# A change to a kernel

A Trainium2 kernel in raw Bass. Each change is traced through the code before it is run; then its result is given, and at the end why.

## The inputs

From the reference program:

~~~python
kernel_name = 'mk_adaln_d2_jaxref_r4_bd8e20'
~~~

The reference program's inputs, by name, type and shape:

~~~text
L0_attn_x: float32 [4, 1024, 256]
L0_attn_Wq: float32 [256, 256]
L0_attn_bq: float32 [256]
L0_attn_Wk: float32 [256, 256]
L0_attn_bk: float32 [256]
L0_attn_Wv: float32 [256, 256]
L0_attn_bv: float32 [256]
L0_attn_Wbeta: float32 [16, 256]
L0_attn_bbeta: float32 [16]
L0_attn_Wo: float32 [256, 256]
L0_attn_bo: float32 [256]
L0_attn_wq_conv: float32 [256, 4]
L0_attn_bq_conv: float32 [256]
L0_attn_wk_conv: float32 [256, 4]
L0_attn_bk_conv: float32 [256]
L0_attn_wv_conv: float32 [256, 4]
L0_attn_bv_conv: float32 [256]
L0_attn_norm_w: float32 [16]
L0_ffn_router_w: float32 [256, 16]
L0_ffn_wg_r: float32 [16, 256, 64]
L0_ffn_wu_r: float32 [16, 256, 64]
L0_ffn_wd_r: float32 [16, 64, 256]
L0_ffn_wg_s: float32 [2, 256, 128]
L0_ffn_wu_s: float32 [2, 256, 128]
L0_ffn_wd_s: float32 [2, 128, 256]
L0_c: float32 [4, 256]
L0_wmod: float32 [256, 1536]
L1_attn_W_in: float32 [256, 256]
L1_attn_b_in: float32 [256]
L1_attn_W_qkva: float32 [2048, 256]
L1_attn_b_qkva: float32 [2048]
L1_attn_W_y: float32 [256, 512]
L1_attn_b_y: float32 [256]
L1_attn_W_out: float32 [256, 256]
L1_attn_b_out: float32 [256]
L1_attn_h0_re: float32 [8, 32, 32]
L1_attn_h0_im: float32 [8, 32, 32]
L1_ffn_uzman_embeddings: float32 [8, 256]
L1_ffn_W1: float32 [8, 256, 1024]
L1_ffn_b1: float32 [8, 1024]
L1_ffn_W2: float32 [8, 1024, 256]
L1_ffn_b2: float32 [8, 256]
L1_ffn_onbellek_durumu: float32 [8]
L1_c: float32 [4, 256]
L1_wmod: float32 [256, 1536]
~~~

## The kernel

This version passes the check below. Parts that the changes do not touch are left out, as marked.

~~~python
from contextlib import ExitStack
import numpy as np
import concourse.bass as bass
from concourse import mybir
F32 = mybir.dt.float32
I32 = mybir.dt.int32
U32 = mybir.dt.uint32
ALU = mybir.AluOpType
ACT = mybir.ActivationFunctionType
AX = mybir.AxisListType
P = 128
B, L, D = 4, 1024, 256
KC = D // P
SEG = 128
NSEG = L // SEG
NT = B * SEG
H0, HD0, TAPS = 16, 16, 4
PAST = TAPS - 1
HC = P // HD0
E0, MID0, SHARED0 = 16, 64, 256
TILES0 = (E0 * MID0 + SHARED0) // P
SHARED_TILES = SHARED0 // P
ROUTED0 = TILES0 - SHARED_TILES
DOWN0 = [(0, 4), (4, 8), (8, 10)]
H1, HD1 = 8, 32
HG = 2
HP = 4
LEVELS = 7
INNER = 5
STEPS = LEVELS + 1
BLK = 32
E1, MID1 = 8, 1024
HT1 = MID1 // P
T1 = 2 * P
REGION = B * L + T1
TILES1 = (2 * B * L + E1 * (T1 - 1)) // T1
SLOT = 1024
SLOTS = 5
UP0_AT, DOWN0_AT = 0, TILES0 // 2
V_AT = DOWN0_AT + len(DOWN0)
QKA_AT = V_AT + 1
Y_AT = QKA_AT + 3
EXPERT_AT = Y_AT + 1
EXPERT_LOADS = [(w, e, half) for e in range(E1) for w in range(2) for half in range(2)]
LOADS = EXPERT_AT + len(EXPERT_LOADS)
STRIDE = 4096
CH = 32
ARENA = 22528
NCH = SEG // CH
SUB_STEPS = (1, 11, 14, 17, 19, 21, 22, 23, 24, 29)
GRAM_BANKS = [(4, 5, 0, 1), (2, 3, 6, 7)]
COLS = {}
def column_layout():
    at = 0
    for name, n in (("bqkv", 6), ("bqkv_conv", 6), ("w_conv", 24), ("norm_w", 1), ("bbeta", 1),
                    ("b_in", 2), ("b_qka", 12), ("b_y", 2), ("b1", E1 * HT1)):
        COLS[name] = (at, n)
        at += n
    return at
NCOLS = column_layout()
CONSTS = {}
def const_layout():
    at = 0
    for name, n in (("ident", P), ("ones16", P), ("ones", P), ("head_of", HP), ("rev16", 16), ("rev8", 8),
                    ("up8", 8), ("masks", LEVELS * 64), ("sel", ROUTED0 * P)):
        CONSTS[name] = (at, n)
        at += n
    return at
NCONST = const_layout()
ROWS = {"bo": (0, D), "b_out": (D, D), "b_v": (2 * D, 512), "cache": (2 * D + 512, E1)}
NROWS = 2 * D + 512 + E1
class Signal:
    def __init__(self, handle, stride):
        self.handle, self.stride, self.count = handle, stride, 0
def build(nc, ins, out):
    with ExitStack() as ctx:
        def sb(name, shape, dt=F32):
            return ctx.enter_context(nc.sbuf_tensor(name, shape, dt))
# ... lines 79 to 94 left out
        before = sb("before", [P, P])
# ... lines 96 to 107 left out
        def col(name, i=0):
            return cols[:, COLS[name][0] + i:COLS[name][0] + i + 1]
        def const(name):
            a, n = CONSTS[name]
            if a > CONSTS["masks"][0]:
                a -= LEVELS * 64
            return consts[:, a:a + n]
        def row(name):
            a, n = ROWS[name]
            return rows[:, a:a + n]
        ident = const("ident")
        sel = const("sel")[0:E0].rearrange("p (c j) -> p c j", c=ROUTED0)
        X = sb("X", [P, B, D])
# ... lines 121 to 130 left out
        VK = sb("VK", [P, 2, B, D])
        Kp = sb("Kp", [P, KC, B, P])
        NA = sb("NA", [P, 2, H0, B, CH])
# ... lines 134 to 143 left out
        def carve(offset, shape):
            n = int(np.prod(shape[1:]))
            flat = arena[0:shape[0], offset:offset + n]
            assert offset + n <= ARENA, (offset, n)
            names = "abcdef"[:len(shape) - 1]
            view = flat if len(shape) == 2 else flat.rearrange(
                f"p ({' '.join(names)}) -> p {' '.join(names)}",
                **{k: v for k, v in zip(names, shape[1:])})
            return view, offset + n
# ... lines 153 to 163 left out
        Nsub, _ = carve(14000, [P, 2, CH, CH])
        sub_prod, _ = carve(16048, [P, 2, CH * CH])
        XX, _ = carve(14000, [P, 2, NCH, H0, HD0])
        WT, _ = carve(16048, [P, KC, NCH, SEG])
        Zc, _ = carve(17072, [P, KC, NCH, P])
        Osq, _ = carve(18096, [P, KC, B, HC, HD0])
        Usub, _ = carve(20480, [P, 2, CH, CH])
# ... lines 171 to 188 left out
        def level_table(hg, lev, r=slice(0, 2)):
            n = NT >> lev
            return TTs[hg][:, r] if lev == 0 else wide_T[:, r, NT - 2 * n:NT - n]
# ... lines 192 to 218 left out
        bank = [ctx.enter_context(nc.psum_tensor(f"bank{i}", [P, 512], F32)) for i in range(8)]
        signals = []
        def signal(name, stride=STRIDE):
            s = Signal(ctx.enter_context(nc.semaphore(name)), stride)
            signals.append(s)
            return s
# ... lines 225 to 234 left out
        passed = signal("passed")
        x_in = signal("x_in", 16)
        x_next_in = signal("x_next_in", 32)
        x_out = signal("x_out", 16)
        ring_in = [signal(f"ring_in{i}", 16 * len(range(i, EXPERT_AT, SLOTS))) for i in range(SLOTS)]
        h_out = signal("h_out", 16 * 2 * B)
        n_out = signal("n_out", 16)
        n_in = signal("n_in", 16 * 2)
        u_out = signal("u_out", 16)
        u_in = signal("u_in", 16 * NCH)
        dve_step = signal("dve_step")
        ln_var_ok = signal("ln_var_ok")
        xn_ok = signal("xn_ok")
        px_free = signal("px_free")
        conv_ok = signal("conv_ok")
        kp_ok = signal("kp_ok")
        na_ok = signal("na_ok")
        sub_ok = signal("sub_ok")
        z_ok = signal("z_ok")
        s_ok = signal("s_ok")
        o_var = signal("o_var")
        on_ok = signal("on_ok")
        logit_sub = signal("logit_sub")
        comb_ok = signal("comb_ok")
        comb_copied = signal("comb_copied")
        hid0_ok = signal("hid0_ok")
        res_taken = signal("res_taken")
        x_done = signal("x_done")
        mag_ok = signal("mag_ok")
        k_neg = signal("k_neg")
        v3_ok = signal("v3_ok")
        a_ok = signal("a_ok")
        q_ready = signal("q_ready")
        masked = signal("masked")
        state_ok = signal("state_ok")
        hsq_ok = signal("hsq_ok")
        rt_var = signal("rt_var")
# ... lines 272 to 332 left out
        zeroed = signal("zeroed")
# ... lines 334 to 353 left out
        def up(s, who=None):
            s.count += 1
            if who is not None:
                last[who] = s
            return s.handle, 1
        def up16(s):
            s.count += 16
            return s.handle, 16
        def top_up(eng, mine):
            for s in mine:
                assert s.count <= s.stride
                if s.count < s.stride:
                    eng.sem_inc(s.handle, s.stride - s.count)
                s.count = 0
        def turns(eng, turn):
            turn(-1, False, True)
            with eng.Fori(0, NSEG - 1) as seg:
                turn(seg, True, True)
            turn(NSEG - 1, True, False)
        n_d = nc.dram_tensor("n_d", (NCH, CH, H0 * B, CH), F32, kind="Internal").ap()
        u_d = nc.dram_tensor("u_d", (2, H0 * B, 2, CH, CH), F32, kind="Internal").ap()
        h_d = nc.dram_tensor("h_d", (E1 * REGION + T1, D), F32, kind="Internal").ap()
        y_d = nc.dram_tensor("y_d", (TILES1 * T1, D), F32, kind="Internal").ap()
        x_d = nc.dram_tensor("x_d", (NSEG, P, B, D), F32, kind="Internal").ap()
# ... lines 378 to 380 left out
        TABLES = [(w_qkv, "w_qkv"), (w_beta, "w_beta"), (w_o, "w_o"), (w_router, "w_router"), (w_in, "w_in"),
# ... lines 382 to 389 left out
        def _(sp):
# ... lines 391 to 399 left out
            for g in range(HG):
                for b in range(B):
                    sp.dma_start(H3[:, g, b, 1:3], ins["h0"][:, g]).then_inc(tables_in.handle, 16)
            def turn(seg, rest, nxt):
                def at(s, k):
                    return s.handle, (seg + 1) * s.stride + k
                sp.wait_ge(started.handle, (seg + 1) * 4 + 4)
                sp.sem_inc(seg_open.handle, 1)
                def load_next():
                    src = x_seg[bass.ds(seg + 2, 1)] if rest else x_seg[1:2]
                    sp.dma_start(X_next, src.rearrange("a p b d -> (a p) b d")).then_inc(*up16(x_next_in))
                if not rest:
                    sp.dma_start(X_next, x_seg[0:1].rearrange("a p b d -> (a p) b d")).then_inc(*up16(x_next_in))
                    sp.wait_ge(*at(xn_ok, 1))
                    load_next()
                def load(n):
# ... lines 416 to 430 left out
                if rest:
                    here = x_seg[bass.ds(seg, 1)] if nxt else x_seg[NSEG - 1:NSEG]
                    sp.wait_ge(x_out.handle, (seg + 1) * x_out.stride)
                    sp.dma_start(X[:, :, :], here.rearrange("a p b d -> (a p) b d")).then_inc(*up16(x_in))
                    for n in range(SLOTS):
                        load(n)
                if nxt:
                    sp.wait_ge(*at(na_ok, 16))
                    sp.dma_start(n_d.rearrange("c s g t -> (c s) (g t)"),
                                 NA[:, 0].rearrange("p h b t -> p (h b t)")).then_inc(*up16(n_out))
                    sp.wait_ge(*at(n_out, 16))
                    for half in range(2):
                        src = n_d[2 * half:2 * half + 2].rearrange("c s g t -> g (c s) t")
                        sp.dma_start(Nsub[64 * half:64 * half + 64].rearrange("p c s t -> p (c s) t"), src)\
                            .then_inc(*up16(n_in))
                if rest:
                    for n in range(SLOTS, EXPERT_AT):
                        load(n)
                if nxt:
                    sp.wait_ge(*at(sub_ok, 1))
                    sp.dma_start(u_d.rearrange("a g c s t -> (a g) (c s t)"),
                                 Usub.rearrange("p c s t -> p (c s t)")).then_inc(*up16(u_out))
                    sp.wait_ge(*at(u_out, 16))
                    for c in range(NCH):
# ... lines 455 to 470 left out
            TURNS = NSEG + 1
# ... lines 472 to 477 left out
            def load_w1(i):
                e = sp.value_load(plan_i[0:1, 0, i:i + 1], min_val=0, max_val=E1 - 1)
                both = ins["w_ring"][bass.ds(e * 4 + EXPERT_AT, 2)]
                sp.dma_start(w1[:, i % 2], both.rearrange("n p c -> p n c")).then_inc(*up16(w1_in[i % 2]))
                sp.dma_start(b1[:, i % 2], ins["cols"][:, bass.ds(e * HT1 + COLS["b1"][0], HT1)])\
                    .then_inc(*up16(w1_in[i % 2]))
            def load_w2(i):
                e = sp.value_load(plan_i[0:1, 0, i:i + 1], min_val=0, max_val=E1 - 1)
                both = ins["w_ring"][bass.ds(e * 4 + EXPERT_AT + 2, 2)]
                sp.dma_start(w2[:, i % 2], both.rearrange("n p c -> p n c")).then_inc(*up16(w2_in[i % 2]))
                sp.dma_start(b2[:, i % 2], ins["b2"][bass.ds(e, 1)].rearrange("a d -> (a d)").partition_broadcast(P))\
                    .then_inc(*up16(w2_in[i % 2]))
            def load_rows(i):
                r = sp.value_load(plan_i[0:1, 1, i:i + 1], min_val=0, max_val=E1 * REGION)
                sp.dma_start(h_rows[:, i % 2], h_d[bass.ds(r, T1)].rearrange("(j p) d -> p j d", p=P))\
                    .then_inc(*up16(rows_in[i % 2]))
            def store_rows(i):
                sp.dma_start(y_d[i * T1:(i + 1) * T1].rearrange("(j p) d -> p j d", p=P), y_rows[:, i % 2])\
                    .then_inc(*up16(y_out[i % 2]))
# ... lines 497 to 528 left out
        def _(act):
            me = "act"
            NTAB = 16 * (len(TABLES) + 6 + HG * B)
# ... lines 532 to 538 left out
            def turn(seg, rest, nxt):
                def at(s, k):
                    return s.handle, (seg + 1) * s.stride + k
                def settle():
                    s = last[me]
                    act.wait_ge(s.handle, (seg + 1) * s.stride + s.count)
                act.wait_ge(seg_open.handle, seg + 2)
                def norm_root(n):
                    act.wait_ge(*at(ln_var_ok, n + 1))
                    act.activation(ln_std[:, :], ln_var[:, :], ACT.Sqrt).then_inc(*up(ln_root, me))
                def norm_modulate(n, blk, which):
                    act.wait_ge(*at(ln_tr, n + 1))
                    for k in range(KC):
                        for b in range(B):
                            ins_ = act.activation(hT[:, k, b, :], bank[k][:, b * SEG:(b + 1) * SEG], ACT.Identity,
                                                  bias=shift_scale[:, blk, which, k, b:b + 1],
                                                  scale=shift_scale[:, blk, which + 1, k, b:b + 1])
                    ins_.then_inc(*up(hT_ok, me))
                def layer_norm(n, blk, which):
                    norm_root(n)
                    norm_modulate(n, blk, which)
                def delta_state():
                    act.wait_ge(*at(tx_mm, 1))
                    for j in range(NCH):
                        act.activation(XX[:, :, j].rearrange("p x h e -> p h x e"),
                                       bank[4 + j][:, :].rearrange("p (h x e) -> p h x e", h=H0, x=2), ACT.Copy)\
                            .then_inc(*up(xx_ok, me))
                    for k in range(KC):
                        act.wait_ge(*at(wt_mm, k + 1))
                        act.activation(WT[:, k].rearrange("p j t -> p (j t)"), bank[6 + k][:, :], ACT.Copy)\
                            .then_inc(*up(wt_ok, me))
                def delta_out():
                    act.wait_ge(*at(az_mm, 1))
                    for k in range(KC):
                        act.activation(Osq[:, k].rearrange("p b h e -> p (b h e)"), bank[4 + k][:, :], ACT.Square)\
                            .then_inc(*up(o_sq, me))
                    act.wait_ge(*at(o_var, 1))
                    act.activation(o_sum[:, 2], o_sum[:, 1], ACT.Sqrt).then_inc(*up(root, me))
                    for k in range(KC):
                        act.wait_ge(*at(ot_mm, k + 1))
                        act.activation(oT[:, k].rearrange("p b t -> p (b t)"), bank[2 + k][:, :], ACT.Copy)\
                            .then_inc(*up(ot_ok, me))
                if rest:
                    norm_root(0)
                if nxt:
# ... lines 584 to 597 left out
                    for z, src in enumerate((Kc, Qc[:, :, :, :])):
                        act.wait_ge(*at(conv_ok, z + 1))
                        for k in range(KC):
                            act.activation(sq[:, z, k], src[:, k], ACT.Square).then_inc(*up(sq_ok, me))
# ... lines 602 to 624 left out
                if rest:
# ... lines 626 to 639 left out
                    def mag_sqrt(hg):
                        act.wait_ge(*at(mag_ok, hg + 1))
                        act.activation(t2[:, 0], t1[:, 0], ACT.Sqrt).then_inc(*up(mag_root, me))
# ... lines 643 to 673 left out
                    for hg in range(HG):
                        act.wait_ge(*at(zeroed, 2))
                        for h in range(HP):
                            for r in range(2):
                                act.activation(Hx[32 * h:32 * h + 32, :, r, h],
                                               H3[32 * h:32 * h + 32, hg, :, 1 - r:3 - r]
                                               .rearrange("p b r e -> p b (r e)"), ACT.Copy)\
                                   .then_inc(*up(hx_ok, me))
                        act.wait_ge(*at(zeroed, 3))
                        lay_far(hg)
                        if hg + 1 < HG:
# ... lines 685 to 732 left out
        def _(dve):
            me = "dve"
            NTAB = 16 * (len(TABLES) + 6 + HG * B)
            steps = [0]
            def once(ins_):
                steps[0] += 1
                ins_.then_inc(mod_rows_taken.handle, 1)
                dve.wait_ge(mod_rows_taken.handle, steps[0])
# ... lines 741 to 752 left out
            dve.tensor_tensor(c_wide, c_wide, silu_c[:, :, :, :].rearrange("p a k b -> p (a k b)").unsqueeze(2)
                              .to_broadcast([P, 2 * KC * B, P]), ALU.mult).then_inc(emb_sq.handle, 1)
            dve.wait_ge(mod_cols.handle, 1)
            once(dve.tensor_copy(shift_scale[:, :, :, :, :].rearrange("p a w k b -> p (a w k b)"), bank[0][:, 0:64]))
# ... lines 757 to 793 left out
            def turn(seg, rest, nxt):
                def at(s, k):
                    return s.handle, (seg + 1) * s.stride + k
                def settle():
                    s = last[me]
                    dve.wait_ge(s.handle, (seg + 1) * s.stride + s.count)
                def step(ins_):
                    ins_.then_inc(*up(dve_step, me))
                    settle()
                def norm_sums(n, rows_=X):
# ... lines 804 to 813 left out
                    step(ins_)
                    dve.tensor_scalar(ln_var[:, :], ln_mv[:, :, 1], 1e-5, None, ALU.add).then_inc(*up(ln_var_ok, me))
                def norm_rows(n, rows_=X):
                    dve.wait_ge(*at(ln_root, n + 1))
                    step(dve.reciprocal(ln_rstd[:, :], ln_std[:, :]))
                    for b in range(B):
                        ins_ = dve.tensor_scalar(xn[:, b, :], rows_[:, b, :], ln_mv[:, b, 0:1], ln_rstd[:, b:b + 1],
                                                 ALU.subtract, ALU.mult)
                    ins_.then_inc(*up(xn_ok, me))
                def layer_norm(n, rows_=X):
                    norm_sums(n, rows_)
                    norm_rows(n, rows_)
                def residual(n, banks, blk, which, bias):
                    for j in range(2):
                        two = slice(2 * j, 2 * j + 2)
                        dve.wait_ge(*at(res, 2 * n + j + 1))
                        y = bank[banks[j]][:, :].rearrange("p (b d) -> p b d", b=2)
                        g = gates[:, blk, which, two]
                        if bias is None:
                            step(dve.tensor_tensor(xn[:, two], y, g, ALU.mult))
                        else:
                            step(dve.tensor_tensor(xn[:, two], y, row(bias).unsqueeze(1).to_broadcast([P, 2, D]),
                                                   ALU.add))
                            step(dve.tensor_tensor(xn[:, two], xn[:, two], g, ALU.mult))
                        dve.tensor_tensor(X[:, two], X[:, two], xn[:, two], ALU.add).then_inc(*up(x_done, me))
                dve.wait_ge(seg_open.handle, seg + 2)
                def flat4(v):
                    return v.rearrange("p k b h -> p (k b h)")
                def substitute(first, end):
                    for t in range(first, end):
                        part = sub_prod[:, :, 0:t * t].rearrange("p c (j s) -> p c j s", s=t)
                        step(dve.tensor_tensor(part, Usub[:, :, 0:t, 0:t],
                                               Nsub[:, :, t, 0:t].unsqueeze(2).to_broadcast([P, 2, t, t]), ALU.mult))
                        step(dve.tensor_reduce(Usub[:, :, 0:t, t], part, AX.X, ALU.add))
                def chunk(c):
                    q = slice(CH * c, CH * c + CH)
                    for k in range(KC):
                        dve.wait_ge(*at(ws_mm, KC * c + k + 1))
                        dve.tensor_tensor(Zc[q, k].rearrange("p j (h e) -> p j h e", e=HD0),
                                          XX[q, 0, :, k * HC:(k + 1) * HC],
                                          bank[2 + k][q, :].rearrange("p (j h e) -> p j h e", j=NCH, e=HD0), ALU.subtract)\
                           .then_inc(*up(z_ok, me))
                    for k in range(KC):
                        dve.wait_ge(*at(su_mm, KC * c + k + 1))
                        step(dve.tensor_tensor(S_add[:, k], bank[6 + k][:, :].rearrange("p (b j) -> p b j", b=B),
                                               const("ones16").unsqueeze(1).to_broadcast([P, B, P]), ALU.mult))
                        dve.tensor_tensor(S0[:, k], S0[:, k], S_add[:, k], ALU.add).then_inc(*up(s_ok, me))
                def delta_out():
                    dve.wait_ge(*at(o_sq, KC))
                    rq = flat4(norms[:, 1])
                    total, var, root_, f = [flat4(o_sum[:, i]) for i in range(4)]
                    step(dve.tensor_reduce(total, Osq.rearrange("p k b h e -> p (k b h) e"), AX.X, ALU.add))
                    step(dve.tensor_tensor(f, rq, rq, ALU.mult))
                    step(dve.tensor_tensor(total, total, f, ALU.mult))
                    dve.tensor_scalar(var, total, 1.0 / HD0, 1e-6, ALU.mult, ALU.add).then_inc(*up(o_var, me))
                    dve.wait_ge(*at(root, 2))
                    step(dve.reciprocal(f, root_))
                    step(dve.tensor_tensor(f, f, rq, ALU.mult))
                    for k in range(KC):
                        dve.tensor_tensor(On[:, k].rearrange("p b h e -> p (b h) e"),
                                          bank[4 + k][:, :].rearrange("p (g e) -> p g e", e=HD0),
                                          o_sum[:, 3, k].rearrange("p b h -> p (b h)").unsqueeze(2)
                                          .to_broadcast([P, B * HC, HD0]), ALU.mult).then_inc(*up(on_ok, me))
                if nxt:
                    if not rest:
# ... lines 879 to 883 left out
                if nxt:
                    for z in range(3):
# ... lines 886 to 888 left out
                        for i in range(TAPS):
                            for k in range(KC):
# ... lines 891 to 896 left out
                                else:
                                    dve.wait_ge(*at(dve_step, dve_step.count - 1))
                                    ins_ = dve.scalar_tensor_tensor(y, PX[:, k, :, i:i + SEG], col("w_conv", 4 * n + i),
                                                                    y, ALU.mult, ALU.add)
                                ins_.then_inc(*up(dve_step, me))
                        settle()
                        for k in range(KC):
                            n = z * KC + k
                            dve.tensor_copy(past[:, n], PX[:, k, :, SEG:]).then_inc(*up(px_free, me))
                        dve.sem_inc(*up(conv_ok))
                    dve.wait_ge(*at(root, 1))
# ... lines 908 to 916 left out
                    for k in range(KC):
                        dve.tensor_tensor(Kp[:, k].rearrange("p b (h d) -> p b h d", d=HD0),
                                          VK[:, 1, :, k * P:(k + 1) * P].rearrange("p b (h d) -> p b h d", d=HD0),
                                          beta_n[:, k].unsqueeze(3).to_broadcast([P, B, HC, HD0]), ALU.mult)\
                           .then_inc(*up(kp_ok, me))
                    for k in range(KC):
                        for g in range(4):
                            dve.wait_ge(*at(gram_mm, k + 1))
                            for x in range(2):
                                dve.tensor_tensor(NA[:, x, k * HC + 2 * g:k * HC + 2 * g + 2],
                                                  bank[GRAM_BANKS[k][g]][:, :]
                                                  .rearrange("p (b x e t) -> p x e b t", b=B, x=2, e=2)[:, x],
                                                  causal[:, x].unsqueeze(1).unsqueeze(1).to_broadcast([P, 2, B, CH]), ALU.mult)\
                                   .then_inc(*up(na_ok, me))
                if rest:
                    def wide(v, n):
                        return v.unsqueeze(2).to_broadcast([P, B, n])
                    def pick(best, hot, scores, tie, rev, s1, s2, m):
                        n = rev.shape[-1]
                        step(dve.tensor_reduce(best, scores, AX.X, ALU.max))
                        step(dve.tensor_tensor(s1, scores, wide(best, n), ALU.is_equal))
                        if tie is not None:
                            step(dve.tensor_scalar(s1, s1, 1e30, -1e30, ALU.mult, ALU.add))
                            step(dve.tensor_tensor(s1, s1, tie, ALU.add))
                            step(dve.tensor_reduce(m, s1, AX.X, ALU.max))
                            step(dve.tensor_tensor(s1, s1, wide(m, n), ALU.is_equal))
                        step(dve.tensor_tensor(s2, s1, rev.unsqueeze(1).to_broadcast([P, B, n]), ALU.mult))
                        step(dve.tensor_reduce(m, s2, AX.X, ALU.max))
                        step(dve.tensor_tensor(hot, s2, wide(m, n), ALU.is_equal))
                    def hidden_tile(i):
                        h = hid0[:, i].rearrange("p b t -> p (b t)")
                        dve.wait_ge(*at(sg_ok, i + 1))
                        dve.wait_ge(*at(up_mm, i + 1))
                        ins_ = dve.tensor_tensor(h, sg0[:, i % 2].rearrange("p b t -> p (b t)"),
                                                 bank[3 * (i % 2) + 1][:, :], ALU.mult)
                        if i >= SHARED_TILES:
                            step(ins_)
                            ins_ = dve.tensor_tensor(h, h, bank[3 * (i % 2) + 2][:, :], ALU.mult)
                        ins_.then_inc(*up(hid0_ok, me))
# ... lines 956 to 968 left out
                    pick(sm[:, 5], lg[:, 7], lg[:, 6], None, const("rev16"), lg[:, 4], lg[:, 5], sm[:, 4])
                    hidden_tile(1)
                    step(dve.tensor_tensor(sm[:, 6], sm[:, 3], sm[:, 5], ALU.add))
                    step(dve.tensor_scalar(sm[:, 6], sm[:, 6], 1e-9, None, ALU.add))
                    step(dve.reciprocal(sm[:, 7], sm[:, 6]))
                    step(dve.tensor_tensor(lg[:, 8], lg[:, 3], lg[:, 7], ALU.add))
                    step(dve.tensor_tensor(lg[:, 8], lg[:, 8], lg[:, 2], ALU.mult))
                    dve.tensor_tensor(lg[:, 9], lg[:, 8], wide(sm[:, 7], E0), ALU.mult).then_inc(*up(comb_ok, me))
                    dve.wait_ge(*at(comb_tr, 1))
                    dve.tensor_copy(combT[:, :, :].rearrange("p b t -> p (b t)"), bank[6][0:E0, :])\
                       .then_inc(*up(comb_copied, me))
                    if nxt:
                        dve.wait_ge(*at(n_in, n_in.stride))
                    for i in range(SHARED_TILES, TILES0):
                        hidden_tile(i)
                        if nxt and i + 1 < TILES0:
                            substitute(*SUB_STEPS[i - SHARED_TILES:i - SHARED_TILES + 2])
                    if nxt:
                        substitute(*SUB_STEPS[ROUTED0:ROUTED0 + 2])
                    residual(1, (6, 7), 0, 1, None)
                    layer_norm(1)
                    if nxt:
                        substitute(SUB_STEPS[-1], CH)
                        dve.sem_inc(*up(sub_ok))
                    def values():
                        for b in range(B):
                            dve.wait_ge(*at(v_mm, b + 1))
                            step(dve.tensor_tensor(V3[:, b, :, 1:3, :].rearrange("p h r e -> p h (r e)"),
                                                   bank[4 + b][:, :].rearrange("p (h j) -> p h j", h=H1),
                                                   row("b_v").rearrange("p (h j) -> p h j", h=H1), ALU.add))
                            dve.tensor_scalar(V3[:, b, :, 0, :], V3[:, b, :, 2, :], -1.0, None, ALU.mult)\
                               .then_inc(*up(v3_ok, me))
                    flat = "p r b t -> p r (b t)"
                    def twice(v):
                        return v.unsqueeze(1).to_broadcast([P, 2, v.shape[-1]])
                    def take_scores(hg, k):
                        width = BLK if k == 0 else BLK // 2
# ... lines 1006 to 1033 left out
                    for hg in range(HG):
# ... lines 1035 to 1059 left out
                        else:
                            dve.wait_ge(*at(zeroed, 1))
                        dve.sem_inc(passed.handle, 1)
                        take_scores(hg, 0)
                        settle()
                        for lev in range(LEVELS):
# ... lines 1066 to 1073 left out
                            def over(v):
                                return v.unsqueeze(1).unsqueeze(3).to_broadcast([P, 2, B * nb, m])
                            def tmp(t):
                                return t[:, :, 0:NT // 2].rearrange("p r (n m) -> p r n m", m=m)
                            q_hi = Q3[:, 1:3].rearrange(half, two=2, m=m)[:, :, :, 1]
                            q_lo = Q3[:, 0:2].rearrange(half, two=2, m=m)[:, :, :, 1]
                            dve.tensor_tensor(tmp(t1), q_hi, over(Tb[:, 0]), ALU.mult).then_inc(*up(dve_step, me))
                            dve.tensor_tensor(tmp(t2), q_lo, over(Tb[:, 1]), ALU.mult).then_inc(*up(dve_step, me))
                            dve.tensor_tensor(ta, w[:, :, :, 0], twice(w[:, 0, :, 1]), ALU.mult).then_inc(*up(dve_step, me))
                            step(dve.tensor_tensor(tb, w[:, :, :, 0], twice(w[:, 1, :, 1]), ALU.mult))
                            dve.tensor_tensor(wider[:, 0], ta[:, 0], tb[:, 1], ALU.subtract)
# ... lines 1085 to 1087 left out
                            if lev == 0:
                                dve.wait_ge(*at(plane_ok, 6 * hg + 6))
                                dve.sem_inc(passed.handle, 1)
                            dve.tensor_tensor(tmp(u1), kk, over(Ta[:, 0]), ALU.mult).then_inc(*up(dve_step, me))
                            dve.tensor_tensor(tmp(u2), kk, over(Ta[:, 1]), ALU.mult).then_inc(*up(dve_step, me))
                            if hg and lev == 0:
                                state_step(hg - 1)
# ... lines 1095 to 1126 left out
                    def flat2(v):
                        return v.rearrange("p b e -> p (b e)")
# ... lines 1129 to 1149 left out
                    step(dve.tensor_scalar(rs[:, 12], rs[:, 11], 1.0, None, ALU.add))
                    step(dve.reciprocal(rs[:, 13], rs[:, 12]))
                    step(dve.tensor_tensor(rs[:, 14], rs[:, 11], rs[:, 13], ALU.mult))
                    step(dve.tensor_copy(share[:, this].rearrange("p s k b -> p (s k b)"),
                                         rs[:, 13:15].rearrange("p k b -> p (k b)")))
                    step(dve.tensor_tensor(next_row[:, :], next_row[:, :], bank[6][:, B * E1:B * E1 + E1], ALU.add))
                    if nxt:
                        layer_norm(3, X_next)
                        delta_out()
                if nxt and not rest:
                    dve.wait_ge(*at(n_in, n_in.stride))
                    substitute(1, CH)
                    dve.sem_inc(*up(sub_ok))
                    layer_norm(1, X_next)
                    for c in range(NCH):
                        chunk(c)
                    delta_out()
                settle()
                top_up(dve, [dve_step, ln_var_ok, xn_ok, px_free, conv_ok, kp_ok, na_ok, sub_ok, z_ok, s_ok, o_var, on_ok,
                             logit_sub, comb_ok, comb_copied, hid0_ok, x_done, mag_ok, v3_ok, a_ok,
                             q_ready, masked, state_ok, hsq_ok, rt_var, rt_gap, hot_ok,
                             pos_ok, k_ready])
                dve.sem_inc(started.handle, 1)
            turns(dve, turn)
            planned = [0]
            def plan_step(ins_):
                planned[0] += 1
                ins_.then_inc(dve_step.handle, 1)
                dve.wait_ge(dve_step.handle, (NSEG + 1) * dve_step.stride + planned[0])
            dve.wait_ge(started.handle, 4 * (NSEG + 1) + 4)
            plan_step(dve.memset(zeros, 0.0))
            nums = plan[:, 0].rearrange("p (a i) -> p a i", i=TILES1)
            count, tiles, end = plan[:, 1, 0:E1], plan[:, 1, E1:2 * E1], plan[:, 1, 2 * E1:3 * E1]
            wide = plan[:, 2]
            expert, first, dummy, local, safe, h_row = [nums[:, a] for a in range(6)]
            shift, jump = plan[:, 1, 3 * E1:4 * E1], plan[:, 1, 4 * E1:5 * E1]
            plan_step(dve.tensor_tensor(count, next_row[:, :], region[:, :], ALU.subtract))
# ... lines 1187 to 1222 left out
            def columns(i):
                dve.wait_ge(turned.handle, i + 1)
                if i >= 2:
                    dve.wait_ge(h1_mm.handle, 4 * (i - 1))
                dve.tensor_copy(h_cols[:, i % 2].rearrange("p k t -> p (k t)"), bank[6 + i % 2][:, :]).then_inc(*up(cols_ok))
            for i in range(2):
                columns(i)
            for i in range(TILES1):
# ... lines 1231 to 1235 left out
                dve.tensor_tensor(y_rows[:, i % 2], bank[4 + i % 2][:, :].rearrange("p (j d) -> p j d", j=2),
                                  b2[:, i % 2].unsqueeze(1).to_broadcast([P, 2, D]), ALU.add).then_inc(*up(y_ok))
            for s in range(NSEG):
                dve.wait_ge(y_back[s % 3].handle, 16 * 2 * B * (s // 3 + 1))
# ... lines 1240 to 1249 left out
                plan_step(dve.tensor_tensor(m, m, gates[:, 1, 1], ALU.mult))
                dve.wait_ge(x_back[s % 3].handle, 16 * (s // 3 + 1))
                dve.tensor_tensor(m, m, x_of[:, s % 3], ALU.add).then_inc(*up(mixed_ok))
        @block.gpsimd
        def _(pool):
            me = "pool"
            pool.iota(apart, [[1, P]], base=0, channel_multiplier=-1).then_inc(numbered.handle, 1)
            pool.iota(counting, [[1, TILES1]], base=0, channel_multiplier=0).then_inc(numbered.handle, 1)
            for c in range(NCH):
                pool.wait_ge(numbered.handle, 2 + c)
                pool.iota(near[CH * c:CH * c + CH, :], [[1, CH]], base=0, channel_multiplier=-1).then_inc(numbered.handle, 1)
            pool.sem_inc(started.handle, 1)
            def turn(seg, rest, nxt):
                def at(s, k):
                    return s.handle, (seg + 1) * s.stride + k
                def settle():
                    s = last[me]
                    pool.wait_ge(s.handle, (seg + 1) * s.stride + s.count)
                if rest:
                    pool.wait_ge(*(at(sub_ok, 1) if nxt else at(ln_var_ok, 2)))
                    pool.sem_inc(passed.handle, 1)
                    pool.memset(near_score.rearrange("p h b r t -> p (h b r t)"), 0.0).then_inc(*up(zeroed, me))
                    pool.memset(Hx[:, :, :, :, :].rearrange("p b r h j -> p (b r h j)"), 0.0).then_inc(*up(zeroed, me))
                    pool.memset(score[:, :, :, :, :].rearrange("p h b r t -> p (h b r t)"), 0.0).then_inc(*up(zeroed, me))
                    settle()
                    pool.wait_ge(*at(h_tok_ok, 2))
                    pool.wait_ge(*at(pos_ok, 1))
                    pool.sem_inc(passed.handle, 1)
                    for k in range(2):
                        for b in range(B):
                            spot = bass.IndirectOffsetOnAxis(ap=pos_now[:, k * B + b:k * B + b + 1], axis=0)
                            pool.indirect_dma_start(out=h_d, out_offset=spot, in_=h_tok[:, b, :], in_offset=None)\
                                .then_inc(h_out.handle, 16)
                    pool.wait_ge(h_out.handle, (seg + 1) * h_out.stride)
                else:
                    pool.wait_ge(seg_open.handle, seg + 2)
                pool.sem_inc(passed.handle, 1)
                top_up(pool, [zeroed])
                pool.sem_inc(started.handle, 1)
            turns(pool, turn)
            pool.wait_ge(spots_ok.handle, 1)
            for s in range(2):
                pool.wait_ge(y_out[s].handle, 16 * len(range(s, TILES1, 2)))
            for s in range(NSEG):
                if s >= 3:
                    pool.wait_ge(mixed_ok.handle, s - 2)
                for k in range(2):
                    for b in range(B):
                        spot = bass.IndirectOffsetOnAxis(ap=y_at[:, s, k, b:b + 1], axis=0)
                        pool.indirect_dma_start(out=y_of[:, s % 3, k, b], out_offset=None, in_=y_d, in_offset=spot)\
                            .then_inc(*up16(y_back[s % 3]))
        @block.tensor
        def _(pe):
            NTAB = 16 * (len(TABLES) + 6 + HG * B)
            mm = pe.matmul
            pe.wait_ge(tables_in.handle, NTAB)
# ... lines 1306 to 1329 left out
            pe.sem_inc(started.handle, 1)
            def turn(seg, rest, nxt):
                def at(s, k):
                    return s.handle, (seg + 1) * s.stride + k
                def rhs(t, k):
                    return t[:, k].rearrange("p b t -> p (b t)")
                def turn_rows(n):
                    pe.wait_ge(*at(xn_ok, n + 1))
                    for k in range(KC):
                        for b in range(B):
                            i_ = pe.transpose(bank[k][:, b * SEG:(b + 1) * SEG], xn[:, b, k * P:(k + 1) * P], ident)
                    i_.then_inc(*up(ln_tr))
                def layer_norm(n):
                    turn_rows(n)
                    pe.wait_ge(*at(hT_ok, n + 1))
                def channels(dst, w, cols_, src, n=KC):
                    for k in range(n):
                        i_ = mm(dst, w[:, k, cols_], rhs(src, k), start=(k == 0), stop=(k == n - 1))
                    return i_
                def tokens(banks, src, w):
                    for j in range(2):
                        for i in range(2):
                            for k in range(KC):
                                i_ = mm(bank[banks[j]][:, i * D:(i + 1) * D], src[:, k, 2 * j + i, :], w[:, k, :],
                                        start=(k == 0), stop=(k == KC - 1))
                        i_.then_inc(*up(res))
                def delta_inputs():
                    for n in range(6):
# ... lines 1358 to 1360 left out
                        if n == 1:
# ... lines 1362 to 1368 left out
                            i_.then_inc(*up(beta_mm))
                    pe.wait_ge(*at(conv_ok, 1))
                    for b in range(B):
                        for k in range(KC):
# ... lines 1373 to 1384 left out
                    pe.wait_ge(*at(px_ok, 6))
                    pe.wait_ge(*at(conv_ok, 3))
                    for b in range(B):
                        for k in range(KC):
# ... lines 1389 to 1393 left out
                    for k in range(KC):
                        pe.wait_ge(*at(kp_ok, k + 1))
                        for b in range(B):
                            i_ = pe.transpose(bank[6 + k][:, b * SEG:(b + 1) * SEG], Kp[:, k, b, :], ident)
# ... lines 1398 to 1420 left out
                def delta_solve():
                    pe.wait_ge(*at(u_in, u_in.stride))
                    pe.wait_ge(*at(v_tok_ok, 2))
                    if rest:
# ... lines 1425 to 1440 left out
                def delta_chunks():
                    if rest:
                        pe.wait_ge(*at(h_tok_ok, 2))
                    for c in range(NCH):
                        q = slice(CH * c, CH * c + CH)
                        for k in range(KC):
                            pe.wait_ge(*at(wt_ok, KC))
                            if c:
                                pe.wait_ge(*at(s_ok, KC * (c - 1) + k + 1))
                            for j in range(NCH):
                                i_ = mm(bank[2 + k][q, j * P:(j + 1) * P], WT[:, k, j, q], S0[:, k, (j - c) % B, :],
# ... lines 1452 to 1457 left out
                        for k in range(KC):
                            pe.wait_ge(*at(z_ok, KC * c + k + 1))
                            for b in range(B):
                                i_ = mm(bank[6 + k][:, b * P:(b + 1) * P], Kp[q, k, b, :], Zc[q, k, (b + c) % NCH, :],
# ... lines 1462 to 1472 left out
                def delta_out():
                    for k in range(KC):
                        pe.wait_ge(*at(on_ok, k + 1))
                        for b in range(B):
                            i_ = pe.transpose(bank[2 + k][:, b * SEG:(b + 1) * SEG],
                                              On[:, k, b].rearrange("p h e -> p (h e)"), ident)
                        i_.then_inc(*up(ot_mm))
# ... lines 1480 to 1486 left out
                if rest:
                    if nxt:
                        pe.wait_ge(*at(na_ok, 16))
                    else:
                        pe.wait_ge(*at(x_done, 2))
# ... lines 1492 to 1497 left out
                    def slot(n):
                        pe.wait_ge(*at(ring_in[n % SLOTS], 16 * (n // SLOTS + 1)))
                        return ring[:, n % SLOTS, :]
                    def spread(i):
                        mm(bank[3 * (i % 2) + 2][:, :], sel[:, i - SHARED_TILES, :], combT[:, :, :].rearrange("e b t -> e (b t)"),
                           start=True, stop=True).then_inc(*up(up_mm))
                    def turn_weights(n, src, width):
                        for b in range(B):
                            i_ = pe.transpose(bank[6][0:width, b * SEG:(b + 1) * SEG], src[:, b, :], ident)
                        i_.then_inc(*up(comb_tr))
# ... lines 1508 to 1680 left out
            def turn_tile(i):
                pe.wait_ge(rows_in[i % 2].handle, 16 * (i // 2 + 1))
                if i >= 2:
                    pe.wait_ge(cols_ok.handle, i - 1)
                for k in range(KC):
                    for j in range(2):
                        i_ = pe.transpose(bank[6 + i % 2][:, k * T1 + j * P:k * T1 + (j + 1) * P],
                                          h_rows[:, i % 2, j, k * P:(k + 1) * P], ident)
                i_.then_inc(*up(turned))
            def hidden(i):
                pe.wait_ge(w1_in[i % 2].handle, 32 * (i // 2 + 1))
                pe.wait_ge(cols_ok.handle, i + 1)
                for t in range(HT1):
                    if i and t % 2 == 0:
                        pe.wait_ge(hid1_ok.handle, 4 * (i - 1) + t // 2 + 1)
                    for k in range(KC):
                        at_ = k * SLOT // KC + t % 4 * P
                        i_ = mm(bank[t // 2][:, (t % 2) * T1:(t % 2 + 1) * T1], w1[:, i % 2, t // 4, at_:at_ + P], h_cols[:, i % 2, k],
                                start=(k == 0), stop=(k == KC - 1))
                    if t % 2:
                        i_.then_inc(*up(h1_mm))
# ... lines 1702 to 1718 left out
INPUTS = {"x": (B, L + SEG, D), "w_qkv": (P, KC, 3 * D), "w_beta": (P, KC, H0), "w_o": (P, KC, D),
# ... lines 1720 to 1722 left out
def constants():
    t = np.zeros((P, NCONST), np.float32)
    def put(name, v):
        a, n = CONSTS[name]
        t[:v.shape[0], a:a + n] = v
# ... lines 1728 to 1732 left out
    put("rev16", np.tile(16.0 - np.arange(16), (P, 1)))
    put("rev8", np.tile(8.0 - np.arange(8), (P, 1)))
    put("up8", np.tile(1.0 + np.arange(8), (P, 1)))
# ... lines 1736 to 1745 left out
def kernel(**inputs):
# ... lines 1747 to 1749 left out
    def chunks(w):
        return w.reshape(-1, P, w.shape[-1]).transpose(1, 0, 2)
    def column(v):
        return v.reshape(-1, P).T
    def planes(w):
        v = w.reshape(HG, P, 4, 2, *w.shape[1:])
        return np.stack([v[g, :, c, r] for g in range(HG) for c in (3, 0, 1) for r in range(2)])
# ... lines 1757 to 1764 left out
    cols_ += [np.tile(a["L0_attn_norm_w"], P // HD0)[:, None], bbeta, column(a["L1_attn_b_in"]),
              planes(b_qkva).T, column(a["L1_attn_b_y"]), column(a["L1_ffn_b1"].reshape(-1))]
    h0 = np.stack([a["L1_attn_h0_re"], a["L1_attn_h0_im"]], 2).reshape(HG, P, 2, HD1).transpose(1, 0, 2, 3)
    def hidden_columns(shared, routed):
        both = [w.transpose(1, 0, 2).reshape(D, -1) for w in (shared, routed)]
        return np.concatenate(both, 1)
# ... lines 1771 to 1801 left out
    ins = {k: nc.dram_tensor(f"in_{k}", v.shape, mybir.dt.from_np(v.dtype), kind="ExternalInput").ap()
           for k, v in arrays.items()}
    out = nc.dram_tensor("out_x", (B, L, D), F32, kind="ExternalOutput").ap()
# ... lines 1805 to 1809 left out
~~~

## The check

Each version is built for the chip and then run in the instruction-level simulator with its race detector on. The run must end, and the outputs must be finite and agree with the reference within bounds. A version can fail by a data race, a semaphore race, a deadlock, NaN or inf, wrong values, a read of memory that it has not written, or a refusal by the build. The simulator fills memory that was never written with NaN and refuses most reads of bytes that still belong to an earlier tile.

## Change 1, to the kernel above

~~~diff
--- before.py
+++ after.py
@@ -47,7 +47,7 @@
 CH = 32
 ARENA = 22528
 NCH = SEG // CH
-SUB_STEPS = (1, 11, 14, 17, 19, 21, 22, 23, 24, 29)
+SUB_STEPS = (1, 8, 13, 16, 18, 20, 22, 24, 25, 28)
 GRAM_BANKS = [(4, 5, 0, 1), (2, 3, 6, 7)]
 COLS = {}
 def column_layout():
@@ -250,6 +250,8 @@
         kp_ok = signal("kp_ok")
         na_ok = signal("na_ok")
         sub_ok = signal("sub_ok")
+        sub_mul = signal("sub_mul")
+        sub_sum = signal("sub_sum")
         z_ok = signal("z_ok")
         s_ok = signal("s_ok")
         o_var = signal("o_var")
@@ -841,10 +843,11 @@
                     return v.rearrange("p k b h -> p (k b h)")
                 def substitute(first, end):
                     for t in range(first, end):
-                        part = sub_prod[:, :, 0:t * t].rearrange("p c (j s) -> p c j s", s=t)
-                        step(dve.tensor_tensor(part, Usub[:, :, 0:t, 0:t],
-                                               Nsub[:, :, t, 0:t].unsqueeze(2).to_broadcast([P, 2, t, t]), ALU.mult))
-                        step(dve.tensor_reduce(Usub[:, :, 0:t, t], part, AX.X, ALU.add))
+                        for c in range(2):
+                            part = sub_prod[:, c, 0:t * t].rearrange("p (j s) -> p j s", s=t)
+                            dve.wait_ge(*at(sub_mul, 2 * (t - 1) + c + 1))
+                            dve.tensor_reduce(Usub[:, c, 0:t, t], part, AX.X, ALU.add).then_inc(*up(sub_sum, me))
+                    settle()
                 def chunk(c):
                     q = slice(CH * c, CH * c + CH)
                     for k in range(KC):
@@ -1165,7 +1168,7 @@
                         chunk(c)
                     delta_out()
                 settle()
-                top_up(dve, [dve_step, ln_var_ok, xn_ok, px_free, conv_ok, kp_ok, na_ok, sub_ok, z_ok, s_ok, o_var, on_ok,
+                top_up(dve, [dve_step, ln_var_ok, xn_ok, px_free, conv_ok, kp_ok, na_ok, sub_ok, sub_sum, z_ok, s_ok, o_var, on_ok,
                              logit_sub, comb_ok, comb_copied, hid0_ok, x_done, mag_ok, v3_ok, a_ok,
                              q_ready, masked, state_ok, hsq_ok, rt_var, rt_gap, hot_ok,
                              pos_ok, k_ready])
@@ -1265,6 +1268,16 @@
                 def settle():
                     s = last[me]
                     pool.wait_ge(s.handle, (seg + 1) * s.stride + s.count)
+                if nxt:
+                    pool.wait_ge(*at(n_in, n_in.stride))
+                    for t in range(1, CH):
+                        for c in range(2):
+                            if t > 1:
+                                pool.wait_ge(*at(sub_sum, 2 * (t - 2) + c + 1))
+                            part = sub_prod[:, c, 0:t * t].rearrange("p (j s) -> p j s", s=t)
+                            pool.tensor_tensor(part, Usub[:, c, 0:t, 0:t],
+                                               Nsub[:, c, t, 0:t].unsqueeze(1).to_broadcast([P, t, t]), ALU.mult)\
+                                .then_inc(*up(sub_mul, me))
                 if rest:
                     pool.wait_ge(*(at(sub_ok, 1) if nxt else at(ln_var_ok, 2)))
                     pool.sem_inc(passed.handle, 1)
@@ -1284,7 +1297,7 @@
                 else:
                     pool.wait_ge(seg_open.handle, seg + 2)
                 pool.sem_inc(passed.handle, 1)
-                top_up(pool, [zeroed])
+                top_up(pool, [zeroed, sub_mul])
                 pool.sem_inc(started.handle, 1)
             turns(pool, turn)
             pool.wait_ge(spots_ok.handle, 1)
~~~

### Trace

1. Hunks in diff order.
 - `SUB_STEPS` becomes `(1, 8, 13, 16, 18, 20, 22, 24, 25, 28)`, the row ranges handed to `substitute`.
 - New semaphores `sub_mul` and `sub_sum`, stride 4096.
 - `substitute` keeps only the reductions, one per c, each waiting `sub_mul` at `2*(t-1)+c+1` and raising `sub_sum`. One `settle()` follows the loop.
 - The Vector `top_up` list gains `sub_sum`.
 - The GpSimd turn gains a loop over t = 1..31 and c = 0, 1 that writes `sub_prod` from `Usub` and `Nsub`. It waits `n_in` and `sub_sum`, and raises `sub_mul`.
 - The GpSimd `top_up` list gains `sub_mul`.

2. Operand legality. `sub_prod`, `Usub` and `Nsub` are all carved from `arena`, in SBUF, so the rule that GpSimd cannot touch PSUM is not met. `Nsub[:, c, t, 0:t].unsqueeze(1)` is [P,1,t] broadcast to [P,t,t]. The old form was [P,2,t] with `unsqueeze(2)`, which is the same product per c. `sub_prod[:, c, 0:t*t]` needs 961 elements at t = 31, within 1024. The shapes hold.

3. Arena spans. `Nsub` is 14000..16048, `sub_prod` is 16048..18096 and `Usub` is 20480..22528. They are disjoint. `WT`, `Zc` and `XX` alias parts of the first two. `XX` and `WT` come from `delta_state`, whose waits on Tensor work lead back to `u_in`. That load follows `u_out` and `sub_ok`, so they come after the substitution. The initial fill of `Usub` and other early users of the arena are in left-out lines, so no finding rests on them.

4. Handshake on both sides in the turn with seg = -1, where `nxt` is true and `rest` false. Vector calls `substitute(1, CH)`, so t = 1..31.
 - t = 1: GpSimd writes both halves with no `sub_sum` wait, and `sub_mul` reaches 2. Vector waits 1 and 2, and `sub_sum` reaches 2.
 - t = 2: GpSimd waits `sub_sum` 1 and 2, then `sub_mul` reaches 4. Vector waits 3 and 4.
 - t = 16: GpSimd waits 29 and 30, and Vector waits 31 and 32.
 - t = 31: GpSimd waits 59 and 60, and Vector waits 61 and 62.
 The reads of column t-1 of `Usub` and the reuse of `sub_prod[:, c]` are both covered by `sub_sum` for the same c. Each GpSimd core stays on its own partitions, so the Trainium skill's warning about a consecutive instruction reading another core's partitions does not apply. The data handshake closes in this turn.

5. End of the same turn on GpSimd. After the t = 31 products the code goes to `pool.wait_ge(seg_open.handle, seg + 2)`, which needs 1. `n_in` implies that this is already met. Then comes `pool.sem_inc(passed.handle, 1)` and `top_up(pool, [zeroed, sub_mul])`, which adds 4096 - 62 = 4034. Can that increment arrive before the last product completes? No `settle()` stands in this branch. The Trainium skill's PSUM page says a sequencer instruction waits only for dispatch, not for completion. With `sub_mul` at 60 or 61, the top-up could then satisfy Vector's wait for 61 or 62. This is a possible semaphore race, left open and dependent on how the increment is issued.

6. The same place with `rest` and `nxt` both true. There GpSimd waits `sub_ok` before its memsets and top-up. `sub_ok` is raised after Vector's reductions have settled, so the race of step 5 is confined to the first turn.

7. Row ranges in the turns with `rest` and `nxt`. `TILES0 = (16*64 + 256)//128 = 10`, `SHARED_TILES = 2` and `ROUTED0 = 8`. `DOWN0` ends at 10, which agrees. The loop is `for i in range(SHARED_TILES, TILES0)` with `if nxt and i + 1 < TILES0`, so `substitute` runs for i = 2..8:
 - i = 2: `[0:2]` gives (1, 8).
 - i = 3: (8, 13).
 - i = 4: (13, 16).
 - i = 5: (16, 18).
 - i = 6: (18, 20).
 - i = 7: (20, 22).
 - i = 8: `[6:8]` gives (22, 24).
 - i = 9: the guard is false, so slice `[7:9]`, which is (24, 25), is never used.
 After the loop `SUB_STEPS[8:10]` gives (25, 28), and later `substitute(SUB_STEPS[-1], CH)` gives (28, 32). Does any call cover t = 24? None of the printed calls does.

8. Comparison with the earlier tuple, since that version passes. There `[6:8]` was (22, 23) and `[8:10]` was (24, 29), so t = 23 was skipped. The old Vector code multiplied and reduced within itself and waited only on its own count. A skipped row therefore left its own column of `Usub` stale, which the later rows read, and could block nothing. The check evidently accepted the result, so that pass does not contradict the arithmetic of step 7.

9. The same gap under the new handshake, at seg = 0, offsets relative to the turn's base of 4096.
 - Vector finishes t = 23 with `sub_sum` at 46.
 - GpSimd at t = 24 waits 45 and 46, both met, and raises `sub_mul` to 48.
 - GpSimd at t = 25, c = 0 waits `sub_sum` for 2*23+0+1 = 47.
 - Vector's `settle()` after (22, 24) needs 46 and passes. It runs `hidden_tile(9)` and enters `substitute(25, 28)`.
 - Vector at t = 25, c = 0 waits `sub_mul` for 2*24+0+1 = 49.
 `sub_sum` is raised only in `substitute` and in Vector's `top_up`, and Vector cannot reach its next increment. `sub_mul` is raised only in the loop that GpSimd is stuck in, and GpSimd's top-up comes after it. GpSimd waits for 47 with 46 present, and Vector waits for 49 with 48 present.

10. Could leftovers lift either count? After seg = -1 both signals are topped to exactly 4096, since `top_up` adds `stride - count`. The printed lines hold no other increment of either. The cycle holds on every schedule, in the first trip of the `Fori` body.

11. Remaining places. `sub_sum` is topped after Vector's `settle()`, so it is ordered. The final turn has `nxt` false, and both counts are 0 and receive the full stride.

12. Weighing. Two faults remain. The unsettled top-up of `sub_mul` at seg = -1 comes earlier but needs an overtaking increment. The mutual wait at row 25 in seg = 0 is certain on every schedule. Ranked by certainty, the forecast is a deadlock between the Vector and GpSimd queues, with a semaphore race report as the alternative.

Verdict before the run: it deadlocks (chance of passing: 3 in 100).

### Result

The version failed with a semaphore race.

~~~text
SemaphoreRace: DVE (I-5276) waits for semaphore $132 sub_mul >= 61, which can be met by Pool (I-10303) (incremented it to 61) and also by Pool (I-10309) (incremented it to 4096): on hardware the wait may pass after either.
~~~

## Trying a fix

Step 5 found it: Pool's I-10303 brings `sub_mul` to 61, I-10309 is the 4034 top-up to 4096, and I-5276 is Vector's wait at t = 31, c = 0. The new Pool loop needs `settle()`. Step 9's gap at row 24 is closed too.

~~~diff
--- before.py
+++ after.py
@@ -48,5 +48,5 @@
 ARENA = 22528
 NCH = SEG // CH
-SUB_STEPS = (1, 8, 13, 16, 18, 20, 22, 24, 25, 28)
+SUB_STEPS = (1, 8, 13, 16, 18, 20, 22, 24, 24, 28)
 GRAM_BANKS = [(4, 5, 0, 1), (2, 3, 6, 7)]
 COLS = {}
@@ -1279,4 +1279,5 @@
                                                Nsub[:, c, t, 0:t].unsqueeze(1).to_broadcast([P, t, t]), ALU.mult)\
                                 .then_inc(*up(sub_mul, me))
+                    settle()
                 if rest:
                     pool.wait_ge(*(at(sub_ok, 1) if nxt else at(ln_var_ok, 2)))
~~~

Pool now waits for its own 62 products, so the top-up is ordered after every increment that Vector counts. The range after the loop becomes (24, 28), so each of the 31 rows is reduced once and both counts reach 62. Pool adds no wait on Vector that could close a cycle. The remaining risk is an arena alias in left-out lines, since Pool may write row 1 earlier than Vector did in the `rest` turns. Chance of passing: 77 in 100.

The patched version passed the check.

The pass confirms that `settle()` cures the semaphore race, and that with (24, 28) the 31 rows run through without a deadlock; the patched version was not run on a chip. Neither hunk was tested alone. In turns with both `rest` and `nxt` the wait repeats what `sub_ok` already orders, so no overlap with Vector is given up. The second 24 in `SUB_STEPS` is `SUB_STEPS[8]`, the start of the range after the loop, so it is what brings row 24 in. The forecast's arena risk was a guess at left-out lines.

## Why change 1 failed

A wait for at least a count tolerates an uncounted increment that could meet it in place of a counted one only if that increment is ordered after the wait, or after the increments that the wait counted. The top-up was ordered after neither: as the Trainium skill's PSUM page puts it, a sequencer instruction waits only for dispatch of earlier engine work.

On a chip, Vector could therefore reduce `sub_prod` before the last product has landed. In the starting kernel Pool topped up only `zeroed`, whose memsets were already followed by `settle()`, and it had no such products in the turn with seg = -1.

The trace in hindsight. Step 12 went wrong. It ranked the race of step 5 behind the deadlock because the race needs "an overtaking increment". The check includes a race detector, which reports a missing order without waiting for the bad schedule, and the turn with seg = -1 comes before anything in seg = 0. Step 5 had already named the missing `settle()` and the dispatch rule, so it could have been closed as a finding instead of "left open".

The second fault, in steps 7 to 10, recounts correctly, but no run showed it: the race stopped the first version before seg = 0.

To carry over. When an engine gains compute work whose semaphore is topped up by a bare `sem_inc` at the turn's end, check in every branch, the first turn included, that something orders the top-up after the increments that other engines count, or after the waits that count them, as `sub_ok` does in step 6. An unordered top-up is reportable even on schedules where it happens to land last, so rank it by where it stands in the program.
